# A change to a kernel

A Trainium2 kernel in raw Bass. Each change is traced through the code before it is run; then its result is given, and at the end why.

## The inputs

From the reference program:

~~~python
kernel_name = 'mk_xattn_ffn_d1_seqx_r4_fa3e8d'
~~~

The reference program's inputs, by name, type and shape:

~~~text
x: float32 [8, 256, 512]
fside_S2_0: float32 [256]
ctx_2048: float32 [8, 256, 512]
L0_xattn_k: float32 [32, 512]
L0_ffn_gate_w: float32 [8, 512]
L0_ffn_shared_wg: float32 [704, 512]
L0_ffn_shared_wu: float32 [704, 512]
L0_ffn_shared_wd: float32 [512, 704]
L0_ffn_exp_wg: float32 [8, 352, 512]
L0_ffn_exp_wu: float32 [8, 352, 512]
L0_ffn_exp_wd: float32 [8, 512, 352]
~~~

## The kernel

This version passes the check below. Parts that the changes do not touch are left out, as marked.

~~~python
from contextlib import ExitStack
import concourse.bass as bass
from concourse import mybir
ALU = mybir.AluOpType
ACT = mybir.ActivationFunctionType
AX_X = mybir.AxisListType.X
F32 = mybir.dt.float32
F16 = mybir.dt.float16
I32 = mybir.dt.int32
U32 = mybir.dt.uint32
P = 128
B, S, L = 8, 256, 512
NH = 8
H = S // NH
LB = L // P
HG = 8
G = H // HG
RG = HG * NH
TG = B * RG
Q = TG // P
T = B * S
COLS = B * NH * NH
E = 8
FF = 352
FK = -(-FF // P)
SFF = 704
SM = -(-SFF // P)
SFP = SM * P
SH_GU = LB * 2 * SFP
SH_W = SH_GU + SM * L
SH_PIECE = 1024
SH_PIECES = SH_W // SH_PIECE
EX_W = 2 * LB * FF + FK * L
# ... lines 34 to 40 stand in the diff
WS = 256.0
SLOTS = -(-TILES // RING) * RING
CONST_W = 4 * P + 20 + SLOTS + Q
KREV = L + P
def xattn_moe(nc, x, ctx_in, skip, krev, gate_w, shared_w, expert_w, consts, table0, zeros, out):
    filters = bass.AP(krev.tensor, 0, [[KREV, H], [1, P], [1, L]])
# ... lines 47 to 54 stand in the diff
            return stack.enter_context(nc.sbuf_tensor(name, shape, dt))
        def sem(name):
            return stack.enter_context(nc.semaphore(name))
        ps = stack.enter_context(nc.psum_tensor("banks", [P, 8, 512], F32))
        arena = sb("arena", [P, E * EX_W], F32)
        place = [0]
# ... lines 61 to 72 left out
        ctx_tok = carve(Q * L).rearrange("p (q l) -> p q l", q=Q)
        x_tok2 = carve(Q * L).rearrange("p (q l) -> p q l", q=Q)
        place[0] = E * EX_W - SH_W
        shared_gu = carve(SH_GU)
        shared_d = carve(SH_W - SH_GU)
        early_experts = (E * EX_W - SH_W) // EX_W
        gu_h, gu_l = shared_gu[:, 0:SH_GU // 2].bitcast(F16), shared_gu[:, SH_GU // 2:SH_GU].bitcast(F16)
        d_n = SH_W - SH_GU
        d_h, d_l = shared_d[:, 0:d_n // 2].bitcast(F16), shared_d[:, d_n // 2:d_n].bitcast(F16)
        experts = arena[:, :].bitcast(F16)
        x_tok = [sb(f"x_tok{i}", [P, Q, L], F32) for i in range(2)] + [x_tok2]
        normed = sb("normed", [P, Q, L], F32)
        mixT = sb("mixT", [P, LB * TG], F32)
        xfh = sb("xfh", [P, LB, TG], F16)
        xfl = sb("xfl", [P, LB, TG], F16)
        silu = sb("silu", [P, 512], F32)
        hm = sb("hm", [P, 512], F32)
# ... lines 90 to 96 stand in the diff
        minus_half = con[:, 4 * P + 8:4 * P + 12]
        first_row = con[:, 4 * P + 12:4 * P + 20]
        tile_no = con[0:1, 4 * P + 20:4 * P + 20 + SLOTS]
# ... lines 100 to 115 left out
        rank = sb("rank", [P, Q, E], F32)
        rankhot = sb("rankhot", [P, Q, 2, E], F32)
        rowf = sb("rowf", [P, Q, 2], F32)
        row = sb("row", [P, Q, 2], I32)
        pair = sb("pair", [P, Q, 2, 2], I32)
        wsum = sb("wsum", [P, Q], F32)
        winv = sb("winv", [P, Q], F32)
        wtop = sb("wtop", [P, Q, 2], F32)
        next_row = sb("next_row", [P, E], F32)
# ... lines 125 to 139 stand in the diff
        hgl = xfl[:, 2, 0:FK * P]
# ... lines 141 to 153 stand in the diff
        kvl_ready = sem("kvl_ready")
        conv_ready = sem("conv_ready")
        prod_done = sem("prod_done")
        mix_done = sem("mix_done")
        v_ready = sem("v_ready")
# ... lines 159 to 165 left out
        outT_ready = sem("outT_ready")
        x1_done = sem("x1_done")
        xf_ready = sem("xf_ready")
# ... lines 169 to 181 left out
        hl_ready = sem("hl_ready")
        down_ready = sem("down_ready")
        base_ready = sem("base_ready")
        piece_h = sem("piece_h")
        piece_l = sem("piece_l")
        gate_split_h = sem("gate_split_h")
        gate_split_l = sem("gate_split_l")
        tiles_ready = sem("tiles_ready")
        dve_step = sem("dve_step")
        pool_passed = sem("pool_passed")
# ... lines 192 to 194 left out
        r_xT = sem("r_xT")
# ... lines 196 to 202 left out
        bank = [ps[:, i, :] for i in range(8)]
        GATE, UP = bank[4], bank[5]
        def turns_of(name, g):
# ... lines 206 to 216 left out
                yield score_ready, g + 1
            elif name == "rank":
# ... lines 219 to 228 stand in the diff
            return bank[6 + (n + k) % 2]
        def backwards(v):
            return bass.AP(v.tensor, v.offset + L - 1, [v.ap[0], [-1, L]])
# ... lines 232 to 235 left out
        def _(sp):
# ... lines 237 to 239 left out
            def next_filter(s, par):
                sp.wait_ge(kvl_ready, s - 1)
                load_filter(s, par)
            def load_tokens(g):
                for b2 in range(2):
# ... lines 245 to 247 left out
                    sp.dma_start(x_tok[g % 3][rows, :, :], x_rows[g].rearrange("(q t) r l -> t r q l", t=2)[b2]
                                 ).then_inc(tok_in[g], 16)
            def store(dst, src, done):
                for b2 in range(2):
                    sp.dma_start(dst.rearrange("(q t) r l -> t r q l", t=2)[b2],
                                 src[b2 * RG:(b2 + 1) * RG, :, :]).then_inc(done, 16)
            def load_shared(i, par):
                sp.dma_start(stage[par][:, 0:SH_PIECE], shared_w[:, bass.ds(i * SH_PIECE, SH_PIECE)]
                             ).then_inc(stage_in[par], 16)
# ... lines 257 to 278 stand in the diff
                if g < G - 1:
                    sp.wait_ge(skip_done, Q * (g + 1))
                    if g >= 2:
# ... lines 282 to 325 stand in the diff
        def _(pool):
            def outer(s, h, g, par):
                v = heads(vT[g % 2])[:, :, bass.ds(h * NH, NH)]
                c = heads(cT[g % 2])[:, :, bass.ds(h * NH, NH)]
                shape = [P, LB * B, NH, NH]
                nc.gpsimd.tensor_tensor(kv[par].rearrange("p (a i j) -> p a i j", i=NH, j=NH),
                                        v[:, :, :, None].to_broadcast(shape), c[:, :, None, :].to_broadcast(shape),
                                        ALU.mult).then_inc(kv_ready, 1)
# ... lines 334 to 346 stand in the diff
            outer(0, 0, 0, 0)
# ... lines 348 to 380 stand in the diff
                pool.sem_inc(pool_passed, 1)
# ... lines 382 to 401 stand in the diff
            def take():
                k = turn[0]
# ... lines 404 to 414 left out
            def convolve(s, par, first=False):
                pe.wait_ge(kvl_ready, s + 1)
                for n in range(LB):
                    if not first:
                        pe.wait_ge(prod_done, LB * s - LB + 1 + n)
                    last = split_products(
                        bank[n],
                        lambda m: (fh[par][:, (n - m) * P:(n - m + 1) * P], fl[par][:, (n - m) * P:(n - m + 1) * P]),
                        lambda m: (kvh[par][:, m * COLS:(m + 1) * COLS], kvl[par][:, m * COLS:(m + 1) * COLS]), n + 1)
                    last.then_inc(conv_ready, 1)
            def transpose_tile(dst, src, done):
                for lb in range(LB):
                    last = nc.tensor.transpose(dst[:, lb * P:(lb + 1) * P], src(lb), ident)
                last.then_inc(done, 1)
# ... lines 429 to 438 left out
            def mix_out(g):
                pe.wait_ge(mix_done, HG * (g + 1))
                for q in range(Q):
                    transpose_tile(take(), lambda lb: mixT[:, lb * TG + q * P:lb * TG + (q + 1) * P], outT_ready)
# ... lines 443 to 456 left out
            def ranks(g):
# ... lines 458 to 466 left out
            def gate_up(g, m):
# ... lines 468 to 477 left out
            def down(g, q):
                if q == 0:
                    pe.wait_ge(hl_ready, SM * (g + 1))
                if q >= 2:
                    pe.wait_ge(base_ready, Q * g + q - 1)
# ... lines 483 to 488 left out
            for q in range(Q):
                prepare(0, q)
# ... lines 491 to 525 stand in the diff
                    last = split_products(
                        bank[half][:, 0:FF],
# ... lines 528 to 547 left out
            def weights_of(t):
                return pe.value_load(tile_w[0:1, bass.ds(t, 1)], min_val=0, max_val=(E - 1) * 2 * EX_W)
            pe.wait_ge(tiles_ready, 1)
# ... lines 551 to 576 stand in the diff
        @block.scalar
        def _(act):
            def high_parts(s, par, n, reuse=True):
                act.wait_ge(filt_in[par], 16 * n)
                if reuse:
                    act.wait_ge(conv_ready, LB * s - LB)
                nc.scalar.activation(fh[par], backwards(filt_raw[par]), ACT.Copy, scale=WS)
                act.wait_ge(kv_ready, s + 1)
                nc.scalar.activation(kvh[par], kv[par], ACT.Copy).then_inc(kvh_ready, 1)
# ... lines 586 to 604 left out
            def gated(g, m):
                act.wait_ge(gu_ready, SM * g + m + 1)
                nc.scalar.activation(silu[:], GATE, ACT.Silu, scale=1 / WS).then_inc(silu_ready, 1)
                act.wait_ge(hm_done, SM * g + m + 2)
                if g > 0:
                    act.wait_ge(down_ready, Q * g)
                nc.scalar.copy(hTh[:, bass.ds(m, 1), :].rearrange("p o t -> p (o t)"), hm[:]).then_inc(hh_ready, 1)
            def piece(dst, par, n, width):
                act.wait_ge(stage_in[par], 16 * n)
# ... lines 614 to 622 stand in the diff
            high_parts(0, 0, 1, reuse=False)
            for g in range(G):
                s0 = g * HG
                high_parts(s0 + 1, 1, s0 // 2 + 1, reuse=(g > 0))
# ... lines 627 to 649 stand in the diff
            for e in range(early_experts, E):
                if e == E - 1:
                    act.wait_ge(down_ready, Q * G)
                expert(e)
            def tile_high(t, par):
                act.wait_ge(r_xT, t + 1)
                nc.scalar.copy(xgh[par], bank[2]).then_inc(r_xh, 1)
# ... lines 657 to 667 stand in the diff
                nc.scalar.copy(hgh, bank[3][:, 0:FK * P]).then_inc(r_hh, 1)
            tile_high(0, 0)
            tile_silu(0)
            tile_high(1, 1)
            tile_hidden_high(0)
# ... lines 673 to 694 stand in the diff
            def link(*ins):
                for i in ins:
                    i.then_inc(dve_step, 1)
                    steps[0] += 1
                dve.wait_ge(dve_step, steps[0])
            def low_parts(s, par):
                dve.wait_ge(kvh_ready, s + 1)
                nc.vector.scalar_tensor_tensor(out=fl[par], in0=backwards(filt_raw[par]), scalar=WS, in1=fh[par],
                                               op0=ALU.mult, op1=ALU.subtract)
                nc.vector.tensor_tensor(kvl[par], kv[par], kvh[par], ALU.subtract).then_inc(kvl_ready, 1)
            def finish(s, h, g):
                if not isinstance(s, int) or s > 0:
                    dve.wait_ge(mix_done, s)
                for n in range(LB):
                    dve.wait_ge(conv_ready, LB * s + n + 1)
                    c = heads(cT[g % 2])[:, n * B:(n + 1) * B, bass.ds(h * NH, NH)]
                    nc.vector.tensor_tensor(
                        prod[:, n * COLS:(n + 1) * COLS].rearrange("p (b i j) -> p b i j", i=NH, j=NH),
# ... lines 713 to 718 stand in the diff
            def moments(src, n):
                link(*[nc.vector.bn_stats(stats[:, q, :], src[:, q, :]) for q in range(Q)])
                link(*[nc.vector.bn_aggr(meanvar[:, q, :], stats[:, q, :]) for q in range(Q)])
                nc.vector.tensor_scalar(var_eps[:], meanvar[:, :, 1], EPS, None, ALU.add).then_inc(var_ready, 1)
                dve.wait_ge(rstd_ready, n + 1)
            def normalise(src, done):
                for q in range(Q):
                    nc.vector.tensor_scalar(normed[:, q, :], src[:, q, :], meanvar[:, q, 0:1], rstd[:, q:q + 1],
                                            ALU.subtract, ALU.mult).then_inc(done, 1)
# ... lines 728 to 734 stand in the diff
                normalise(x_tok[g % 3], v_ready)
            def skip_product(g, q):
                if q > 0:
                    dve.wait_ge(skipsum_ready, Q * g + q)
                dve.wait_ge(v_ready, Q * g + q + 1)
                nc.vector.scalar_tensor_tensor(out=skipped[:], in0=ctx_tok[:, q, :], scalar=skip_col[:, g:g + 1],
                                               in1=normed[:, q, :], op0=ALU.mult, op1=ALU.mult).then_inc(skip_ready, 1)
# ... lines 742 to 754 left out
                    nc.vector.tensor_tensor(xfl[:, :, c], turn_bank("xf", g, q).rearrange("p (a t) -> p a t", a=LB),
                                            xfh[:, :, c], ALU.subtract).then_inc(xfl_ready, 1)
# ... lines 757 to 769 left out
            def pairs(g):
# ... lines 771 to 776 stand in the diff
                nc.vector.tensor_tensor(next_row[:], next_row[:], t[:, Q * E:(Q + 1) * E], ALU.add
# ... lines 778 to 791 left out
            def tile_table():
# ... lines 793 to 799 left out
                link(nc.vector.tensor_tensor(past[:], tile_no[:, :, None].to_broadcast(shape),
                                             n_end[:, None, :].to_broadcast(shape), ALU.is_ge))
# ... lines 802 to 812 stand in the diff
                                               op1=ALU.mult).then_inc(hm_done, 1)
                dve.wait_ge(hh_ready, SM * g + m + 1)
                one = "p o t -> p (o t)"
                nc.vector.tensor_tensor(hTl[:, bass.ds(m, 1), :].rearrange(one), hm[:],
                                        hTh[:, bass.ds(m, 1), :].rearrange(one), ALU.subtract).then_inc(hl_ready, 1)
            def add_shared(g, q):
                dve.wait_ge(down_ready, Q * g + q + 1)
                r = x_tok[g % 3][:, q, :]
                nc.vector.scalar_tensor_tensor(out=r, in0=bank[4 + q % 2], scalar=1 / WS, in1=r, op0=ALU.mult,
                                               op1=ALU.add).then_inc(base_ready, 1)
            def mixed(g):
                for q in range(Q):
                    dve.wait_ge(outT_ready, Q * g + q + 1)
                    r = x_tok[g % 3][:, q, :]
                    nc.vector.scalar_tensor_tensor(out=r, in0=turn_bank("out", g, q), scalar=1 / WS, in1=r,
                                                   op0=ALU.mult, op1=ALU.add).then_inc(x1_done, 1)
                dve.wait_ge(x1_done, Q * (g + 1))
                moments(x_tok[g % 3], 2 * g + 2 if g < G - 1 else 2 * G - 1)
                normalise(x_tok[g % 3], xf_ready)
            def piece(dst, high, par, n, width):
                dve.wait_ge(piece_h, n + 1)
                nc.vector.scalar_tensor_tensor(out=dst, in0=stage[par][:, 0:width], scalar=WS, in1=high, op0=ALU.mult,
                                               op1=ALU.subtract).then_inc(piece_l, 1)
            def expert(e):
# ... lines 837 to 843 stand in the diff
            dve.wait_ge(gate_split_h, 1)
            nc.vector.scalar_tensor_tensor(out=gate_l[:], in0=gate_raw[:], scalar=WS, in1=gate_h[:], op0=ALU.mult,
# ... lines 846 to 849 left out
            low_parts(0, 0)
            for g in range(G):
                s0 = g * HG
                low_parts(s0 + 1, 1)
                finish(s0, 0, g)
                if g == 0:
                    for i in range(3):
# ... lines 857 to 898 stand in the diff
                    add_shared(G - 1, 2 * (e - early_experts))
                    add_shared(G - 1, 2 * (e - early_experts) + 1)
            def tile_low(t, par):
                dve.wait_ge(r_xh, t + 1)
                nc.vector.tensor_tensor(xgl[par], bank[2], xgh[par], ALU.subtract).then_inc(r_xl, 1)
# ... lines 904 to 925 left out
def constants():
    import numpy as np
    con = np.zeros((P, CONST_W), np.float32)
# ... lines 929 to 931 left out
    con[:, 2 * P:3 * P] = p[:, None] < p[None, :]
    con[:, 3 * P:4 * P] = 1
# ... lines 934 to 940 stand in the diff
    table[:, 0] = T + np.arange(TROWS) % P
    return con, table, np.zeros((P, L), np.float32)
def kernel(x, fside_S2_0, ctx_2048, L0_xattn_k, L0_ffn_gate_w, L0_ffn_shared_wg, L0_ffn_shared_wu, L0_ffn_shared_wd,
# ... lines 944 to 956 left out
    con, table, zeros = constants()
# ... lines 958 to 964 left out
    arrays = {
        "x": a["x"], "ctx": a["ctx"], "skip": np.tile(a["skip"].reshape(G, RG).T, (2, 1)),
# ... lines 967 to 979 left out
~~~

## The check

Each version is built for the chip and then run in the instruction-level simulator with its race detector on. The run must end, and the outputs must be finite and agree with the reference within bounds. A version can fail by a data race, a semaphore race, a deadlock, NaN or inf, wrong values, a read of memory that it has not written, or a refusal by the build. The simulator fills memory that was never written with NaN and refuses most reads of bytes that still belong to an earlier tile.

## Change 1, to the kernel above

~~~diff
--- before.py
+++ after.py
@@ -34,7 +34,8 @@
 EX_PARTS = 4
 EX_PIECE = EX_W // EX_PARTS
 TILES = 2 * T // P + E - 1
-TROWS = E * T + E * P
+EROWS = T + P
+TROWS = E * EROWS + P
 RING = 4
 EPS = 1e-5
 ROUTE_SCALE = 2.5
@@ -47,8 +48,7 @@
     x_rows = x.rearrange("b (g r) l -> g b r l", r=RG)
     ctx_rows = ctx_in.rearrange("b (g r) l -> g b r l", r=RG)
     out_rows = out[0:T, :].rearrange("(b g r) l -> g b r l", b=B, g=G)
-    xf_dram = nc.dram_tensor("normed_tokens", [T + P, L], F32).ap()
-    xf_rows = xf_dram[0:T, :].rearrange("(b g r) l -> g b r l", b=B, g=G)
+    pair_rows = nc.dram_tensor("pair_rows", [TROWS, L], F32).ap()
     table = nc.dram_tensor("pair_table", [TROWS, 2], I32).ap()
     with ExitStack() as stack:
         def sb(name, shape, dt):
@@ -90,7 +90,10 @@
         skipped = hm
         hTh = sb("hTh", [P, SM, TG], F16)
         hTl = sb("hTl", [P, SM, TG], F16)
-        stage = [sb(f"stage{i}", [P, EX_PIECE], F32) for i in range(2)]
+        stages = sb("stages", [P, 2 * EX_PIECE], F32)
+        stage = [stages[:, 0:EX_PIECE], stages[:, EX_PIECE:2 * EX_PIECE],
+                 x_tok[1].rearrange("p q l -> p (q l)")[:, 0:EX_PIECE], mixT[:, 0:EX_PIECE]]
+        kept = [stages[:, 0:Q * L].rearrange("p (q l) -> p q l", q=Q)] * 2 + [ctx_tok, normed]
         con = sb("con", [P, CONST_W], F32)
         ident, block8, before, ones = (con[:, i * P:(i + 1) * P] for i in range(4))
         iota8 = con[:, 4 * P:4 * P + 8]
@@ -125,15 +128,17 @@
         n_i = sb("n_i", [1, E], I32)
         n_f = sb("n_f", [1, E], F32)
         n_end = sb("n_end", [1, E], F32)
-        past, past_n = (mixT[0:1, i * L:i * L + SLOTS * E].rearrange("p (t e) -> p t e", e=E) for i in range(2))
+        pad_row = sb("pad_row", [1, E], I32)
+        past, past_n = (mixT[0:1, EX_PIECE + i * SLOTS * E:EX_PIECE + (i + 1) * SLOTS * E]
+                        .rearrange("p (t e) -> p t e", e=E) for i in range(2))
         t_exp = sb("t_exp", [1, SLOTS], F32)
         t_start = sb("t_start", [1, SLOTS], F32)
         t_row = sb("t_row", [1, SLOTS], F32)
         tile_row = sb("tile_row", [1, SLOTS], I32)
         tile_w = sb("tile_w", [1, SLOTS], I32)
         ids = [sb(f"ids{i}", [P, 2], I32) for i in range(RING)]
-        xg = [mixT[:, i * L:(i + 1) * L] for i in range(2)]
-        yg = [mixT[:, (2 + i) * L:(3 + i) * L] for i in range(2)]
+        xg = [x_tok[1][:, i, :] for i in range(RING)]
+        yg = [mixT[:, i * L:(i + 1) * L] for i in range(RING)]
         xgh = [xfh[:, i, :] for i in range(2)]
         xgl = [xfl[:, i, :] for i in range(2)]
         hgh = xfh[:, 2, 0:FK * P]
@@ -141,13 +146,15 @@
         const_in = sem("const_in")
         tok_in = [sem(f"tok_in{g}") for g in range(G)]
         filt_in = [sem(f"filt_in{i}") for i in range(2)]
-        stage_in = [sem(f"stage_in{i}") for i in range(2)]
+        stage_in = [sem(f"stage_in{i}") for i in range(RING)]
         init_done = sem("init_done")
         base_stored = sem("base_stored")
-        xf_stored = sem("xf_stored")
+        rows_kept = sem("rows_kept")
+        rows_sent = sem("rows_sent")
+        pads_stored = sem("pads_stored")
         pairs_stored = sem("pairs_stored")
         ids_in = [sem(f"ids_in{i}") for i in range(RING)]
-        gathered = [sem(f"gathered{i}") for i in range(2)]
+        rows_in = [sem(f"rows_in{i}") for i in range(RING)]
         added = sem("added")
         kv_ready = sem("kv_ready")
         kvh_ready = sem("kvh_ready")
@@ -219,10 +226,9 @@
                 yield rank_used, g + 1
         turn_order = [("prep", 0)]
         for g in range(G):
-            turn_order += [("xf", g - 1), ("rank", g - 1)] if g > 0 else []
+            turn_order += [("out", g - 1), ("xf", g - 1), ("rank", g - 1)] if g > 0 else []
             turn_order += [("prep", g + 1)] if g < G - 1 else []
-            turn_order += [("out", g)]
-        turn_order += [("xf", G - 1), ("rank", G - 1)]
+        turn_order += [("out", G - 1), ("xf", G - 1), ("rank", G - 1)]
         turn_read = [t for name, g in turn_order for t in turns_of(name, g)]
         def turn_bank(name, g, k):
             n = sum(len(list(turns_of(*w))) for w in turn_order[:turn_order.index((name, g))])
@@ -257,22 +263,24 @@
             def next_shared(i, par):
                 sp.wait_ge(piece_l, i - 1)
                 load_shared(i, par)
+            def load_piece(e, c):
+                sp.dma_start(stage[c], expert_w[bass.ds(e, 1), :, c * EX_PIECE:(c + 1) * EX_PIECE]
+                             .rearrange("e p n -> (e p) n")).then_inc(stage_in[c], 16)
             def load_expert(e):
                 for c in range(EX_PARTS):
-                    par = (SH_PIECES + c) % 2
-                    sp.wait_ge(piece_l, SH_PIECES - 1 + e * EX_PARTS + c)
-                    sp.dma_start(stage[par][:], expert_w[bass.ds(e, 1), :, c * EX_PIECE:(c + 1) * EX_PIECE]
-                                 .rearrange("e p n -> (e p) n")).then_inc(stage_in[par], 16)
+                    sp.wait_ge(piece_l, SH_PIECES + (e - 1) * EX_PARTS + c + 1)
+                    load_piece(e, c)
             load_tokens(0)
             sp.dma_start(con[:], consts).then_inc(const_in, 16)
             sp.dma_start(skip_col[:], skip).then_inc(const_in, 16)
             sp.dma_start(gate_raw[:], gate_w).then_inc(const_in, 16)
             load_filter(0, 0)
             load_filter(1, 1)
+            sp.wait_ge(tok_in[0], 64)
             load_shared(0, 0)
             load_shared(1, 1)
             sp.dma_start(table, table0).then_inc(init_done, 16)
-            sp.dma_start(xf_dram[T:T + P, :], zeros).then_inc(init_done, 16)
+            sp.dma_start(pair_rows[E * EROWS:TROWS, :], zeros).then_inc(init_done, 16)
             sp.dma_start(out[T:T + P, :], zeros).then_inc(init_done, 16)
             for g in range(G):
                 s0 = g * HG
@@ -282,44 +290,69 @@
                         sp.wait_ge(base_stored, 32 * (g - 1))
                     load_tokens(g + 1)
                 next_filter(s0 + 2, 0)
+                next_filter(s0 + 3, 1)
                 if g == 0:
-                    next_shared(2, 0)
+                    for i in range(2, 5):
+                        next_shared(i, i % 2)
                 else:
+                    if g == 1:
+                        sp.wait_ge(piece_l, SH_PIECES)
+                    elif g == 2:
+                        sp.wait_ge(rows_sent, 16 * 2 * Q)
                     sp.wait_ge(xf_ready, Q * g)
-                    store(xf_rows[g - 1], normed, xf_stored)
-                pairs = 3 if g < G - 1 else 2
-                with sp.Fori(0, pairs) as j:
-                    for u in range(2):
-                        next_filter(s0 + 3 + 2 * j + u, (1 + u) % 2)
-                        if g == 0:
-                            next_shared(3 + 2 * j + u, (1 + u) % 2)
-                next_filter(s0 + 3 + 2 * pairs, 1)
-                if g > 0:
-                    sp.wait_ge(base_ready, Q * g)
-                    store(out_rows[g - 1], x_tok[(g - 1) % 3], base_stored)
-            sp.wait_ge(xf_ready, Q * G)
-            store(xf_rows[G - 1], normed, xf_stored)
-            with sp.Fori(0, E - 1) as e:
+                    sp.dma_start(kept[g - 1], normed[:]).then_inc(rows_kept, 16)
+                next_filter(s0 + 4, 0)
+                if g < G - 1:
+                    with sp.Fori(0, 2) as j:
+                        for u in range(2):
+                            next_filter(s0 + 5 + 2 * j + u, (1 + u) % 2)
+                            if g == 0:
+                                next_shared(5 + 2 * j + u, (1 + u) % 2)
+                    next_filter(s0 + 9, 1)
+                    if g > 0:
+                        sp.wait_ge(base_ready, Q * g)
+                        store(out_rows[g - 1], x_tok[(g - 1) % 3], base_stored)
+                else:
+                    for h in range(5, HG):
+                        next_filter(s0 + h, h % 2)
+            sp.wait_ge(rows_sent, 16 * 2 * Q * 2)
+            load_piece(0, 0)
+            load_piece(0, 1)
+            sp.wait_ge(base_stored, 32 * 2)
+            load_piece(0, 2)
+            sp.wait_ge(outT_ready, Q * G)
+            load_piece(0, 3)
+            with sp.Fori(1, 4) as e:
+                load_expert(e)
+            sp.wait_ge(base_ready, Q * (G - 1))
+            store(out_rows[G - 2], x_tok[(G - 2) % 3], base_stored)
+            with sp.Fori(4, E - 1) as e:
                 load_expert(e)
             sp.wait_ge(base_ready, Q * G)
             store(out_rows[G - 1], x_tok[(G - 1) % 3], base_stored)
             load_expert(E - 1)
-            def load_ids(t, slot):
+            sp.wait_ge(tiles_ready, 1)
+            for e in range(E):
+                r = sp.value_load(pad_row[0:1, e:e + 1], min_val=e * EROWS, max_val=e * EROWS + T)
+                sp.dma_start(pair_rows[bass.ds(r, P), :], zeros).then_inc(pads_stored, 16)
+            def load_tile(t, slot):
                 r = sp.value_load(tile_row[0:1, bass.ds(t, 1)], min_val=0, max_val=TROWS - P)
+                sp.dma_start(xg[slot], pair_rows[bass.ds(r, P), :]).then_inc(rows_in[slot], 16)
                 sp.dma_start(ids[slot][:], table[bass.ds(r, P), :]).then_inc(ids_in[slot], 16)
-            sp.wait_ge(tiles_ready, 1)
-            sp.wait_ge(pairs_stored, 16 * G * Q * 2)
+            sp.wait_ge(pads_stored, 16 * E)
+            sp.wait_ge(rows_sent, 16 * 2 * Q * G)
+            sp.wait_ge(pairs_stored, 16 * 2 * Q * G)
+            sp.wait_ge(piece_l, SH_PIECES + E * EX_PARTS)
             for t in range(RING):
-                load_ids(t, t)
+                load_tile(t, t)
             with sp.Fori(0, TILES // RING - 1) as j:
                 for u in range(RING):
                     sp.wait_ge(added, 16 * (j * RING + u + 1))
-                    load_ids(RING + j * RING + u, u)
+                    load_tile(RING + j * RING + u, u)
             for t in range(TILES // RING * RING, TILES):
                 sp.wait_ge(added, 16 * (t - RING + 1))
-                load_ids(t, t % RING)
+                load_tile(t, t % RING)
             sp.wait_ge(base_stored, 32 * G)
-            sp.wait_ge(xf_stored, 32 * G)
             sp.wait_ge(init_done, 48)
             sp.wait_ge(added, 16 * TILES)
         @block.gpsimd
@@ -334,13 +367,20 @@
             def inverse_root(n):
                 pool.wait_ge(var_ready, n + 1)
                 nc.gpsimd.tensor_tensor(rstd[:], var_eps[:], minus_half, ALU.pow).then_inc(rstd_ready, 1)
-            def store_pairs(g):
+            def send_pairs(g):
                 pool.wait_ge(pair_ready, g + 1)
+                if g < G - 1:
+                    pool.wait_ge(rows_kept, 16 * (g + 1))
                 for q in range(Q):
                     for k in range(2):
-                        nc.gpsimd.indirect_dma_start(
-                            out=table, out_offset=bass.IndirectOffsetOnAxis(ap=row[:, q, k:k + 1], axis=0),
-                            in_=pair[:, q, k, :], in_offset=None).then_inc(pairs_stored, 16)
+                        place = bass.IndirectOffsetOnAxis(ap=row[:, q, k:k + 1], axis=0)
+                        nc.gpsimd.indirect_dma_start(out=pair_rows, out_offset=place, in_=kept[g][:, q, :],
+                                                     in_offset=None).then_inc(rows_sent, 16)
+                for q in range(Q):
+                    for k in range(2):
+                        place = bass.IndirectOffsetOnAxis(ap=row[:, q, k:k + 1], axis=0)
+                        nc.gpsimd.indirect_dma_start(out=table, out_offset=place, in_=pair[:, q, k, :],
+                                                     in_offset=None).then_inc(pairs_stored, 16)
             pool.wait_ge(const_in, 48)
             inverse_root(0)
             pool.wait_ge(tokT_done, 2 * Q)
@@ -348,33 +388,27 @@
             pool.wait_ge(init_done, 48)
             for g in range(G):
                 s0 = g * HG
-                if g == 0:
-                    outer(s0 + 1, 1, g, 1)
-                else:
-                    pool.wait_ge(kvl_ready, s0)
-                    outer(s0 + 1, 1, g, 1)
+                for h in range(1, 4):
+                    if s0 + h >= 2:
+                        pool.wait_ge(kvl_ready, s0 + h - 1)
+                    outer(s0 + h, h, g, h % 2)
+                    if h == 1 and g > 0:
+                        inverse_root(2 * g)
                 if g < G - 1:
                     inverse_root(2 * g + 1)
-                with pool.Fori(0, 3) as j:
+                with pool.Fori(0, 2) as j:
                     for u in range(2):
-                        pool.wait_ge(kvl_ready, s0 + 2 * j + u + 1)
-                        outer(s0 + 2 + 2 * j + u, 2 + 2 * j + u, g, u)
+                        pool.wait_ge(kvl_ready, s0 + 3 + 2 * j + u)
+                        outer(s0 + 4 + 2 * j + u, 4 + 2 * j + u, g, u)
                 if g < G - 1:
                     pool.wait_ge(tokT_done, 2 * Q * (g + 2))
                     pool.wait_ge(kvl_ready, s0 + HG - 1)
                     outer(s0 + HG, 0, g + 1, 0)
-                inverse_root(2 * g + 2 if g < G - 1 else 2 * G - 1)
-                if g > 0:
-                    store_pairs(g - 1)
-            store_pairs(G - 1)
-            def gather(slot, par, n):
-                pool.wait_ge(ids_in[slot], 16 * n)
-                pool.sem_inc(pool_passed, 1)
-                pool.wait_ge(xf_stored, 32 * G)
-                nc.gpsimd.indirect_dma_start(
-                    out=xg[par], out_offset=None, in_=xf_dram,
-                    in_offset=bass.IndirectOffsetOnAxis(ap=ids[slot][:, 0:1], axis=0)).then_inc(gathered[par], 16)
-            def add_tile(t, slot, par):
+                if g > 0:
+                    send_pairs(g - 1)
+            inverse_root(2 * G - 1)
+            send_pairs(G - 1)
+            def add_tile(t, slot):
                 pool.wait_ge(r_y, t + 1)
                 if not isinstance(t, int) or t > 0:
                     pool.wait_ge(added, 16 * t)
@@ -382,20 +416,13 @@
                 pool.wait_ge(base_stored, 32 * G)
                 nc.gpsimd.indirect_dma_start(
                     out=out, out_offset=bass.IndirectOffsetOnAxis(ap=ids[slot][:, 0:1], axis=0),
-                    in_=yg[par], in_offset=None, compute_op=ALU.add).then_inc(added, 16)
-            pool.wait_ge(outT_ready, Q * G)
-            gather(0, 0, 1)
-            gather(1, 1, 1)
-            pool.wait_ge(r_xT, 1)
-            gather(2, 0, 1)
-            add_tile(0, 0, 0)
+                    in_=yg[slot], in_offset=None, compute_op=ALU.add).then_inc(added, 16)
+            add_tile(0, 0)
             with pool.Fori(0, (TILES - 3) // RING) as j:
                 for u in range(1, RING + 1):
-                    pool.wait_ge(r_xT, RING * j + u + 1)
-                    gather((u + 2) % RING, u % 2, j + 1 + (u + 2) // RING)
-                    add_tile(RING * j + u, u % RING, u % 2)
+                    add_tile(RING * j + u, u % RING)
             for t in range(TILES - 2, TILES):
-                add_tile(t, t % RING, t % 2)
+                add_tile(t, t % RING)
         @block.tensor
         def _(pe):
             turn = [0]
@@ -491,35 +518,45 @@
             for g in range(G):
                 s0 = g * HG
                 convolve(s0, 0, first=(g == 0))
+                if g > 0:
+                    mix_out(g - 1)
+                convolve(s0 + 1, 1)
                 if g == 1:
                     pe.wait_ge(piece_l, SH_PIECES)
                 if g > 0:
                     normed_out(g - 1)
-                with pe.Fori(0, 3) as j:
+                for h in range(2, 4):
+                    convolve(s0 + h, h % 2)
+                    if g > 0:
+                        gate_up(g - 1, h - 2)
+                with pe.Fori(0, 2) as j:
                     for u in range(2):
-                        convolve(s0 + 1 + 2 * j + u, (1 + u) % 2)
+                        convolve(s0 + 4 + 2 * j + u, u)
                         if g > 0:
-                            gate_up(g - 1, 2 * j + u)
+                            gate_up(g - 1, 2 + 2 * j + u)
                 if g > 0:
                     ranks(g - 1)
-                for q in range(Q):
-                    if g < G - 1:
+                if g < G - 1:
+                    for q in range(Q):
                         prepare(g + 1, q)
                     if g > 0:
-                        down(g - 1, q)
-                convolve(s0 + HG - 1, 1)
-                mix_out(g)
+                        for q in range(Q):
+                            down(g - 1, q)
+            down(G - 2, 0)
+            down(G - 2, 1)
+            mix_out(G - 1)
+            down(G - 2, 2)
+            down(G - 2, 3)
             normed_out(G - 1)
-            with pe.Fori(0, early_experts) as m:
+            gate_up(G - 1, 0)
+            ranks(G - 1)
+            with pe.Fori(1, SM) as m:
                 gate_up(G - 1, m)
-            for m in range(early_experts, SM):
-                gate_up(G - 1, m)
-            ranks(G - 1)
             for q in range(Q):
                 down(G - 1, q)
-            def tile_in(t, par, n):
-                pe.wait_ge(gathered[par], n)
-                transpose_tile(bank[2], lambda lb: xg[par][:, lb * P:(lb + 1) * P], r_xT)
+            def tile_in(t, slot, n):
+                pe.wait_ge(rows_in[slot], 16 * n)
+                transpose_tile(bank[2], lambda lb: xg[slot][:, lb * P:(lb + 1) * P], r_xT)
             def tile_gate_up(t, par, w):
                 pe.wait_ge(r_xl, t + 1)
                 for half in range(2):
@@ -551,26 +588,26 @@
             pe.wait_ge(piece_l, SH_PIECES + E * EX_PARTS)
             pe.wait_ge(base_ready, Q * G)
             pe.wait_ge(prod_done, LB * H)
-            tile_in(0, 0, 16)
+            tile_in(0, 0, 1)
             tile_gate_up(0, 0, weights_of(0))
-            tile_in(1, 1, 16)
+            tile_in(1, 1, 1)
             tile_hidden(0)
             for t in range(1, RING + 1):
                 tile_gate_up(t, t % 2, weights_of(t))
-                tile_in(t + 1, (t + 1) % 2, 16 * ((t + 1) // 2 + 1))
+                tile_in(t + 1, (t + 1) % RING, (t + 1) // RING + 1)
                 tile_down(t - 1, weights_of(t - 1))
                 tile_hidden(t)
             with pe.Fori(1, (TILES - 3) // RING) as j:
                 for u in range(1, RING + 1):
                     t = RING * j + u
                     tile_gate_up(t, u % 2, weights_of(t))
-                    tile_in(t + 1, (u + 1) % 2, 32 * j + 16 * ((u + 1) // 2 + 1))
+                    tile_in(t + 1, (u + 1) % RING, j + (u + 1) // RING + 1)
                     tile_down(t - 1, weights_of(t - 1))
                     tile_hidden(t)
             for t in range(TILES - 2, TILES):
                 tile_gate_up(t, t % 2, weights_of(t))
                 if t + 1 < TILES:
-                    tile_in(t + 1, (t + 1) % 2, 16 * ((t + 1) // 2 + 1))
+                    tile_in(t + 1, (t + 1) % RING, (t + 1) // RING + 1)
                 tile_down(t - 1, weights_of(t - 1))
                 tile_hidden(t)
             tile_down(TILES - 1, weights_of(TILES - 1))
@@ -614,9 +651,8 @@
                 nc.scalar.activation(dst, stage[par][:, 0:width], ACT.Copy, scale=WS).then_inc(piece_h, 1)
             def expert(e):
                 for c in range(EX_PARTS):
-                    i = SH_PIECES + c
-                    piece(experts[:, bass.ds(e * (2 * EX_W) + c * EX_PIECE, EX_PIECE)], i % 2,
-                          i // 2 + 1 + e * (EX_PARTS // 2), EX_PIECE)
+                    shared = len(range(c, SH_PIECES, 2)) if c < 2 else 0
+                    piece(experts[:, bass.ds(e * (2 * EX_W) + c * EX_PIECE, EX_PIECE)], c, shared + e + 1, EX_PIECE)
             act.wait_ge(const_in, 48)
             nc.scalar.activation(gate_h[:], gate_raw[:], ACT.Copy, scale=WS).then_inc(gate_split_h, 1)
             turned(0)
@@ -627,23 +663,35 @@
                 if g == 0:
                     for i in range(3):
                         piece(d_h[:, i * SH_PIECE:(i + 1) * SH_PIECE], i % 2, i // 2 + 1, SH_PIECE)
-                else:
+                high_parts(s0 + 2, 0, s0 // 2 + 2)
+                if g > 0:
                     normed_high(g - 1)
-                with act.Fori(0, 3) as j:
+                high_parts(s0 + 3, 1, s0 // 2 + 2)
+                if g > 0:
+                    gated(g - 1, 0)
+                with act.Fori(0, 2) as j:
                     for u in range(2):
-                        high_parts(s0 + 2 + 2 * j + u, u, s0 // 2 + 2 + j)
+                        high_parts(s0 + 4 + 2 * j + u, u, s0 // 2 + 3 + j)
                         if g == 0:
                             piece(gu_h[:, bass.ds((2 * j + u) * SH_PIECE, SH_PIECE)], (1 + u) % 2, j + 2 + u, SH_PIECE)
                         else:
-                            gated(g - 1, 2 * j + u)
+                            gated(g - 1, 1 + 2 * j + u)
+                if g == 0:
+                    for i in range(7, SH_PIECES):
+                        piece(gu_h[:, (i - 3) * SH_PIECE:(i - 2) * SH_PIECE], i % 2, i // 2 + 1, SH_PIECE)
+                else:
+                    gated(g - 1, SM - 1)
                 if g < G - 1:
                     turned(g + 1)
                     high_parts(s0 + HG, 0, s0 // 2 + HG // 2 + 1)
+            act.wait_ge(mix_done, H)
+            expert(0)
             normed_high(G - 1)
-            act.wait_ge(mix_done, H)
-            with act.Fori(0, early_experts) as m:
+            gated(G - 1, 0)
+            act.wait_ge(rows_sent, 16 * 2 * Q * (G - 1))
+            with act.Fori(1, early_experts) as m:
+                expert(m)
                 gated(G - 1, m)
-                expert(m)
             for m in range(early_experts, SM):
                 gated(G - 1, m)
             act.wait_ge(base_stored, 32 * (G - 1))
@@ -657,11 +705,12 @@
             def tile_silu(t):
                 act.wait_ge(r_gu, t + 1)
                 nc.scalar.activation(silu[:, 0:FF], bank[0][:, 0:FF], ACT.Silu, scale=1 / WS).then_inc(r_silu, 1)
-            def tile_out(t, slot, par):
+            def tile_out(t, slot, n):
+                act.wait_ge(ids_in[slot], 16 * n)
                 act.wait_ge(r_down, t + 1)
-                if not isinstance(t, int) or t >= 2:
-                    act.wait_ge(added, 16 * (t - 1))
-                nc.scalar.activation(yg[par], bank[4], ACT.Copy, scale=ids[slot][:, 1:2].bitcast(F32)
+                if not isinstance(t, int) or t >= RING:
+                    act.wait_ge(added, 16 * (t - RING + 1))
+                nc.scalar.activation(yg[slot], bank[4], ACT.Copy, scale=ids[slot][:, 1:2].bitcast(F32)
                                      ).then_inc(r_y, 1)
             def tile_hidden_high(t):
                 act.wait_ge(r_hT, t + 1)
@@ -673,22 +722,22 @@
             for t in range(1, RING + 1):
                 tile_silu(t)
                 tile_high(t + 1, (t + 1) % 2)
-                tile_out(t - 1, (t - 1) % RING, (t - 1) % 2)
+                tile_out(t - 1, (t - 1) % RING, (t - 1) // RING + 1)
                 tile_hidden_high(t)
             with act.Fori(1, (TILES - 3) // RING) as j:
                 for u in range(1, RING + 1):
                     t = RING * j + u
                     tile_silu(t)
                     tile_high(t + 1, (u + 1) % 2)
-                    tile_out(t - 1, (u - 1) % RING, (u - 1) % 2)
+                    tile_out(t - 1, u - 1, j + 1)
                     tile_hidden_high(t)
             for t in range(TILES - 2, TILES):
                 tile_silu(t)
                 if t + 1 < TILES:
                     tile_high(t + 1, (t + 1) % 2)
-                tile_out(t - 1, (t - 1) % RING, (t - 1) % 2)
+                tile_out(t - 1, (t - 1) % RING, (t - 1) // RING + 1)
                 tile_hidden_high(t)
-            tile_out(TILES - 1, (TILES - 1) % RING, (TILES - 1) % 2)
+            tile_out(TILES - 1, (TILES - 1) % RING, (TILES - 1) // RING + 1)
         @block.vector
         def _(dve):
             steps = [0]
@@ -713,6 +762,8 @@
                         bank[n].rearrange("p (b i j) -> p b i j", i=NH, j=NH),
                         c[:, :, :, None].to_broadcast([P, B, NH, NH]), ALU.mult).then_inc(prod_done, 1)
                 dve.wait_ge(prod_done, LB * s + LB)
+                if isinstance(h, int) and h == 0 and g > 0:
+                    dve.wait_ge(outT_ready, Q * g)
                 nc.vector.tensor_reduce(heads(mixT)[:, :, bass.ds(h * NH, NH)],
                                         prod.rearrange("p (a i j) -> p a j i", i=NH, j=NH), AX_X, ALU.add
                                         ).then_inc(mix_done, 1)
@@ -728,7 +779,7 @@
             def values(g):
                 dve.wait_ge(tok_in[g], 64)
                 if g >= 2:
-                    dve.wait_ge(xf_stored, 32 * (g - 1))
+                    dve.wait_ge(rows_kept, 16 * (g - 1))
                 moments(x_tok[g % 3], 0 if g == 0 else 2 * g - 1)
                 if g >= 2:
                     dve.wait_ge(xfT_ready, Q * (g - 1))
@@ -771,6 +822,7 @@
                 t = turn_bank("rank", g, 0)
                 if g > 0:
                     dve.wait_ge(pairs_stored, 16 * 2 * Q * g)
+                    dve.wait_ge(rows_sent, 16 * 2 * Q * g)
                 dve.wait_ge(rank_ready, g + 1)
                 link(nc.vector.tensor_tensor(rank[:], t[:, 0:Q * E].rearrange("p (q e) -> p q e", e=E),
                                              next_row[:, None, :].to_broadcast([P, Q, E]), ALU.add))
@@ -802,11 +854,13 @@
                 link(nc.vector.tensor_tensor(past_n[:], past[:], n_f[:, None, :].to_broadcast(shape), ALU.mult),
                      nc.vector.tensor_reduce(t_exp[:], past[:], AX_X, ALU.add))
                 link(nc.vector.tensor_reduce(t_start[:], past_n[:], AX_X, ALU.add),
-                     nc.vector.scalar_tensor_tensor(out=t_row[:], in0=t_exp[:], scalar=float(T // P), in1=tile_no,
+                     nc.vector.scalar_tensor_tensor(out=t_row[:], in0=t_exp[:], scalar=float(EROWS // P), in1=tile_no,
                                                     op0=ALU.mult, op1=ALU.add))
                 link(nc.vector.tensor_tensor(t_row[:], t_row[:], t_start[:], ALU.subtract),
                      nc.vector.tensor_scalar(tile_w[:], t_exp[:], float(E - 1), float(2 * EX_W), ALU.min, ALU.mult))
-                nc.vector.tensor_scalar(tile_row[:], t_row[:], float(P), None, ALU.mult).then_inc(tiles_ready, 1)
+                link(nc.vector.tensor_copy(pad_row[:], next_row[0:1, :]))
+                nc.vector.tensor_scalar(tile_row[:], t_row[:], float(E * EROWS // P), float(P), ALU.min, ALU.mult
+                                        ).then_inc(tiles_ready, 1)
             def gated(g, m):
                 dve.wait_ge(silu_ready, SM * g + m + 1)
                 nc.vector.scalar_tensor_tensor(out=hm[:], in0=UP, scalar=1 / WS, in1=silu[:], op0=ALU.mult,
@@ -837,7 +891,7 @@
                 for c in range(EX_PARTS):
                     at = e * (2 * EX_W) + c * EX_PIECE
                     piece(experts[:, bass.ds(at + EX_W, EX_PIECE)], experts[:, bass.ds(at, EX_PIECE)],
-                          (SH_PIECES + c) % 2, SH_PIECES + e * EX_PARTS + c, EX_PIECE)
+                          c, SH_PIECES + e * EX_PARTS + c, EX_PIECE)
             dve.wait_ge(const_in, 48)
             nc.vector.tensor_copy(next_row[:], first_row).then_inc(hm_done, 1)
             values(0)
@@ -857,42 +911,63 @@
                         c = slice(i * SH_PIECE, (i + 1) * SH_PIECE)
                         piece(d_l[:, c], d_h[:, c], i % 2, i, SH_PIECE)
                 else:
+                    mixed(g - 1)
+                low_parts(s0 + 2, 0)
+                finish(s0 + 1, 1, g)
+                if g > 0:
                     normed_low(g - 1)
+                low_parts(s0 + 3, 1)
+                finish(s0 + 2, 2, g)
+                if g > 0:
                     pick(g - 1)
+                    gated(g - 1, 0)
                 if g < G - 1:
                     values(g + 1)
-                with dve.Fori(0, 3) as j:
+                with dve.Fori(0, 2) as j:
                     for u in range(2):
-                        h = 1 + 2 * j + u
-                        low_parts(s0 + h + 1, u)
-                        finish(s0 + h, h, g)
+                        h = 4 + 2 * j + u
+                        low_parts(s0 + h, u)
+                        finish(s0 + h - 1, h - 1, g)
                         if g == 0:
                             c = bass.ds((2 * j + u) * SH_PIECE, SH_PIECE)
                             piece(gu_l[:, c], gu_h[:, c], (1 + u) % 2, 3 + 2 * j + u, SH_PIECE)
                         else:
-                            gated(g - 1, 2 * j + u)
-                if g > 0:
+                            gated(g - 1, 1 + 2 * j + u)
+                finish(s0 + HG - 1, HG - 1, g)
+                if g == 0:
+                    for i in range(7, SH_PIECES):
+                        c = slice((i - 3) * SH_PIECE, (i - 2) * SH_PIECE)
+                        piece(gu_l[:, c], gu_h[:, c], i % 2, i, SH_PIECE)
+                else:
+                    gated(g - 1, SM - 1)
                     pairs(g - 1)
                 if g < G - 1:
                     skip_product(g + 1, 0)
-                for q in range(Q):
-                    if g < G - 1:
+                    for q in range(Q):
                         skip_term(g + 1, q)
                     if g > 0:
-                        add_shared(g - 1, q)
-                finish(s0 + HG - 1, HG - 1, g)
-                if g < G - 1:
+                        add_shared(g - 1, 0)
+                        add_shared(g - 1, 1)
                     low_parts(s0 + HG, 0)
-                mixed(g)
+                    if g > 0:
+                        add_shared(g - 1, 2)
+                        add_shared(g - 1, 3)
+            add_shared(G - 2, 0)
+            add_shared(G - 2, 1)
+            mixed(G - 1)
+            add_shared(G - 2, 2)
+            add_shared(G - 2, 3)
             normed_low(G - 1)
             pick(G - 1)
-            with dve.Fori(0, early_experts) as m:
+            expert(0)
+            gated(G - 1, 0)
+            pairs(G - 1)
+            tile_table()
+            with dve.Fori(1, early_experts) as m:
+                expert(m)
                 gated(G - 1, m)
-                expert(m)
             for m in range(early_experts, SM):
                 gated(G - 1, m)
-            pairs(G - 1)
-            tile_table()
             for e in range(early_experts, E):
                 expert(e)
                 if e < E - 1:
@@ -934,7 +1009,7 @@
     c = 4 * P
     con[:, c:c + 8] = np.arange(8)
     con[:, c + 8:c + 12] = -0.5
-    con[:, c + 12:c + 20] = np.arange(E) * T
+    con[:, c + 12:c + 20] = np.arange(E) * EROWS
     con[:, c + 20:c + 20 + SLOTS] = np.arange(SLOTS)
     con[:, c + 20 + SLOTS:] = (np.arange(Q)[None] * 2 + p[:, None] // RG) * S + p[:, None] % RG
     table = np.zeros((TROWS, 2), np.int32)
~~~

### Trace

1. Hunks in order.
- Constants: EROWS = T+P, TROWS = E*EROWS+P. DRAM `pair_rows` replaces `xf_dram`.
- SBUF: `stages` is one buffer. stage[2] and stage[3] alias x_tok[1] and mixT; `kept` aliases stages, ctx_tok and normed. `past`/`past_n` move in mixT; `pad_row` is new; xg and yg become four-deep.
- Semaphores: rows_kept, rows_sent, pads_stored, rows_in; `xf_stored` and `gathered` go.
- `turn_order`: "out" of g-1 is now added in group g, still directly before "xf" of g-1.
- SP: filters, shared pieces, kept copies, expert pieces, pads, tile loads.
- Pool: the outer products and inverse_root are reordered, send_pairs scatters rows, and gather goes.
- PE: mix_out(g-1) moves into group g after convolve(s0); gate_up and down are respread.
- ACT: high_parts, gated and expert are reordered, and tile_out takes a ring slot.
- DVE: finish gains a wait on outT_ready, mixed(g-1) moves into group g, tile_table is capped, and base rows change.

2. Sizes. H = 32, HG = 8, G = 4, RG = 64, TG = 512, Q = 4, T = 2048, SM = 6, SH_PIECES = 9, EX_W = 4352, EX_PIECE = 1088, TILES = 39, SLOTS = 40, EROWS = 2176, TROWS = 17536. `past` and `past_n` occupy mixT columns 1088 to 1727, beside stage[3] at 0 to 1087 and inside 2048. `stages` has 2176 columns, and kept needs 2048.

3. Do padded rows stay in bounds and get written? Expert e's pad starts at most at e*2176+2048 and ends at (e+1)*2176. The table cap is 8*2176/128 = 136, so the last row start is 17408 = TROWS-128, whose rows are zeroed under init_done. Tile loads follow `sp.wait_ge(pads_stored, 16 * E)` and the two full scatter counts. These addresses are sound.

4. Filters and shared pieces, group 0. SP loads filters 2 and 3, shared 2, 3 and 4 (piece_l 1, 2, 3), filter 4, then filters 5 to 8 with shared 5 to 8, then filter 9. DVE splits pieces 0 to 2 before low_parts(2), pieces 3 to 6 in the loop, then 7 and 8. Shared 5 waits for piece_l 4, which piece 3 gives after low_parts(4), and filter 4 is already loaded. ACT's counts agree: filter 4 is `s0 // 2 + 3` = 3 on parity 0. No cycle here.

5. Is normed copied out before it is overwritten? values(2) waits for rows_kept 16 and values(3) for 32. mixed(3) has no such wait of its own. Its moments call waits for rstd_ready 8, raised by Pool's `inverse_root(2 * G - 1)`. Before that, Pool ran send_pairs(2), which waits for rows_kept 48. The copy into ctx_tok has therefore landed before normalise writes normed.

6. Can a rstd index mismatch? mixed(0) uses n = 2, and Pool in group 1 does inverse_root(2) after outer(s0+1), then inverse_root(3) for values(2). At the end mixed(2) takes 6 and mixed(3) takes 7. The indices agree.

7. mixT reuse. mix_out(g-1) now runs inside group g, so the first reduction of group g would overwrite mixT under the transposes. The new lines in finish are `if isinstance(h, int) and h == 0 and g > 0:` / `dve.wait_ge(outT_ready, Q * g)`. That covers the overwrite, but what must happen before outT_ready reaches Q*g?

8. PE's side at g = 1: convolve(8, 0), then mix_out(0), then convolve(9, 1). mix_out does `for q in range(Q): transpose_tile(take(), ..., outT_ready)`, four times, one increment each. Each tile is LB*128 = 512 fp32 columns, and the Trainium skill's PSUM page gives 2 KiB, or 512 fp32 values, per bank. One tile fills one bank. The turn banks are only 6 and 7, from `bank[6 + (n + k) % 2]`. So q = 0 and q = 2 share a bank, as do q = 1 and q = 3. The q = 2 transpose cannot be written until the reader of q = 0 is finished.

9. Who reads the q = 0 bank? Only mixed(0): `dve.wait_ge(outT_ready, Q * g + q + 1)`, then scalar_tensor_tensor with `in0=turn_bank("out", g, q)` and `.then_inc(x1_done, 1)`. The body of take and the "out" branch of turns_of are left out. The list `turn_read`, built from (semaphore, value) pairs such as `yield score_ready, g + 1`, is the printed sign that a turn waits for the reader two turns earlier.

10. DVE's side at g = 1: low_parts(9, 1), finish(8, 0, 1), then in the else branch `mixed(g - 1)`. Inside finish, conv_ready 33 to 36 come from convolve(8), which precedes mix_out(0). The products are made and prod_done reaches 36. DVE next waits for outT_ready 4. By hand: PE transposes q = 0 (outT_ready 1) and q = 1 (outT_ready 2), then holds q = 2 for x1_done 1. DVE holds for outT_ready 4 and has not reached mixed(0), the only source of x1_done. Neither engine can pass.

11. Could another path free it? `h` is the Python integer 0 in finish(s0, 0, g) and g is a Python integer, so the wait is emitted for g = 1. In group 0 PE runs no mix_out and DVE no mixed, so no x1_done exists before group 1. DVE takes its queue in order, so mixed(0) cannot pass the wait. ACT and Pool never read the "out" banks. In the old order mixed(g) ran at the end of group g, beside PE's mix_out, and finish had no outT_ready wait; its reads then freed the banks one by one. If take did not wait, q = 2 would instead overwrite an unread bank, which would also be a failure.

12. Remaining places. stage[2] loads after base_stored 64, when x_tok[1] has been stored. stage[3] loads after outT_ready 16. load_piece(0, 0) follows rows_sent 256, after stages was last read as kept. ACT's experts 1 to 4 follow rows_sent 384, protecting ctx_tok. The exact arena columns are in omitted lines. None of this is reached before group 1's stall.

13. Weighing. The cycle between PE's third "out" transpose and DVE's new wait in finish(8, 0, 1) does not depend on timing, since four full-bank tiles pass through two banks whose only reader sits behind the wait for all four. No earlier fault was found in group 0. The forecast is a deadlock early in group 1, with a bank overwrite the only alternative should take carry no reader wait.

Verdict before the run: it deadlocks (chance of passing: 4 in 100).

### Result

The version deadlocked.

~~~text
DeadlockException: Deadlock detected!
simulate(): machine quiescent with 44 timeline(s) still parked — deadlock:
  core 0 I-136: parked on SemWait { wait: SyncWait { sync_type: semaphore, id: 142, ant_name: Some("xf_ready"), wait_mode: sem_ge_imm, wait_value: Some(4), wait_reg: None }, receive_overhead_ns: 0 }
  core 0 I-1643: parked on SemWait { wait: SyncWait { sync_type: semaphore, id: 141, ant_name: Some("x1_done"), wait_mode: sem_ge_imm, wait_value: Some(1), wait_reg: None }, receive_overhead_ns: 29 }
  core 0 I-6573: parked on SemWait { wait: SyncWait { sync_type: semaphore, id: 126, ant_name: Some("kv_ready"), wait_mode: sem_ge_imm, wait_value: Some(11), wait_reg: None }, receive_overhead_ns: 8 }
[cut]
~~~

## Trying a fix

Steps 8 to 10 found this fault: I-1643 is parked on x1_done 1, while DVE holds outT_ready 4 in finish(8, 0, 1). The xf_ready 4 and kv_ready 11 waits fit work behind mixed(0). Run mixed(g - 1) before that finish and keep its mixT guard.

~~~diff
--- before.py
+++ after.py
@@ -906,4 +906,6 @@
                 s0 = g * HG
                 low_parts(s0 + 1, 1)
+                if g > 0:
+                    mixed(g - 1)
                 finish(s0, 0, g)
                 if g == 0:
@@ -911,6 +913,4 @@
                         c = slice(i * SH_PIECE, (i + 1) * SH_PIECE)
                         piece(d_l[:, c], d_h[:, c], i % 2, i, SH_PIECE)
-                else:
-                    mixed(g - 1)
                 low_parts(s0 + 2, 0)
                 finish(s0 + 1, 1, g)
~~~

PE's mix_out(g - 1) needs only earlier products and convolve(s0), so mixed(g - 1) can free both banks before finish needs all four transposes. Its rstd comes from Pool after outer(s0 + 1), which needs kvl_ready s0, already given. The order of moments is unchanged. The remaining risk is a fault that group 1's stall hid, mainly in the arena aliases or the tail; the printed counts found none, so passing is more likely than not. Chance of passing: 77 in 100.

The patched version failed with a data race.

~~~text
RaceCondition: Single-core race (core 0)
WRITE(hm) without proper synchronization with prior op READ(hm) which is DVE instruction #597, but this WRITE is only synchronized with DVE instructions through #596.
Prior Instruction I-8727 : DVE TensorTensor out=[dt.float16@hTl_set:R[DVE_tmp_8734][[3072, 128], [1, 512]]] in=[dt.float32@hm_set:[[512, 128], [1, 512]], dt.float16@hTh_set:R[DVE_tmp_8732][[3072, 128], [1, 512]]] op=AluOpType.subtract  update:S[hl_ready]++1
[cut]
~~~

### A second try, on top of the first

The run shows the first fault gone: group 1's stall is passed, and a race that it hid now shows. I-8727 is gated's last TensorTensor, the read of hm as DVE instruction #597, and the later write of hm is ordered only after #596. The register offset on hTl puts it in a Fori, most likely the closing Fori(1, early_experts). Change 1 turned gated, expert into expert, gated there. load_expert(m) waits on piece_l for expert m - 1, given before gated(G - 1, m - 1), so stage_in and piece_h say nothing of that read; hm_done and hh_ready also precede it. gated(G - 1, 4) and gated(G - 1, 5) now even stand adjacent. The repair here makes DVE wait for its own read. A wait on hl_ready inside gated covers every call and skipped's reuse of hm.

~~~diff
--- before.py
+++ after.py
@@ -870,4 +870,5 @@
                 nc.vector.tensor_tensor(hTl[:, bass.ds(m, 1), :].rearrange(one), hm[:],
                                         hTh[:, bass.ds(m, 1), :].rearrange(one), ALU.subtract).then_inc(hl_ready, 1)
+                dve.wait_ge(hl_ready, SM * g + m + 1)
             def add_shared(g, q):
                 dve.wait_ge(down_ready, Q * g + q + 1)
~~~

Each call of gated raises hl_ready once, in order, so SM * g + m + 1 is exactly the count after its own subtraction, and the wait depends on nothing but DVE's issued work. It cannot deadlock, and every later write of hm follows the read. The count uses the same register expression as the silu_ready wait. What remains is the unrun tail: the last experts, the pads and the tile ring may hold another lost ordering. Chance of passing: 66 in 100.

The patched version passed the check.

The passing run confirms both patches together; neither end state is tested on a chip. The order of mixed(g - 1) frees the banks, and the wait on hl_ready orders a real read before a real write, so both cure. The first holds finish(s0, 0, g) behind all of mixed(g - 1). The second also waits in the group loops, where finish's prod_done already gave the order, and finish's outT_ready wait is now redundant.

## Why change 1 failed

The first rule comes from the code: on an in-order queue, a wait must not stand ahead of the work that its increments depend on. Before change 1, `mixed(g)` closed group g with no such wait ahead of it. A chip would hang too; the hang page of the Trainium skill names unsatisfiable semaphore waits.

The second rule is that program order on the vector queue does not by itself order a read of `hm` before its next write; a wait has to cover the read's completion. The Trainium skill's Vector engine page likewise does not take one queue as enough for a read after a write. Here it is a write after a read, and it is the race detector that asks for the wait; whether a chip would give wrong values without it is not tested.

Before change 1 the order came through the expert pieces. `load_expert` waited for `SH_PIECES - 1 + e * EX_PARTS + c`, so the load of piece 2 of expert m followed the vector engine's piece 0, which came after `gated(G - 1, m)`. Its stage_in and then piece_h carried that order back to the vector queue before the next `gated`. The change waits for the same piece of the previous expert instead, and this alone cuts that path between rounds of the loop. The swap of `expert(m)` and `gated(G - 1, m)` also leaves no piece between `gated(G - 1, 4)` and `gated(G - 1, 5)`. That no other path gives the order, through the left-out body of `gate_up` for instance, is taken from the message.

The trace in hindsight. The forecast of a deadlock was right, and by the true cause; steps 7 to 10 decided it and hold. Steps 8 and 9 rested on the left-out body of `take` and the left-out "out" branch of `turns_of`, inferred from `turn_read`; the message settles that inference, and with it the alternative in step 11, an overwrite of an unread bank: PE does hold. Step 12 looked at the tail for buffers but not for the reuse of `hm` between calls of `gated`, where the first fix's run showed a second fault. The left-out arena columns remain open to a reader, though the patched version ran through them and passed.

To carry over. When a producer's and a reader's work move into a later group and a wait for all tiles is added, count the banks the tiles rotate through and check that the reader of the first tile does not stand behind that wait on the same in-order queue. When loads are allowed to run earlier or calls are swapped, check too which reuse of a scratch buffer the old semaphore path ordered in passing.
